# A change to a kernel

A Trainium2 kernel in Tile for eight cores. Each change is traced through the code before it is run; then its result is given, and at the end why.

## The inputs

From the reference program:

~~~python
kernel_name = 'mk_adj_resnorm_d2_adj_r2_54deed'
~~~

The reference program's inputs, by name, type and shape, before any split over the cores:

~~~text
x: bfloat16 [4096, 256]
adj: bfloat16 [4096, 4096]
L0_gnn_W: bfloat16 [256, 256]
L0_gnn_b: bfloat16 [256]
L1_gnn_W_sa: bfloat16 [256, 256]
L1_gnn_a_sa: bfloat16 [1, 512]
L1_gnn_W_gcnb: bfloat16 [256, 256]
L1_gnn_b_gcnb: bfloat16 [256]
L1_gnn_Wa: bfloat16 [1, 512]
L1_gnn_ba: bfloat16 [1]
L1_gnn_Wb: bfloat16 [1, 512]
L1_gnn_bb: bfloat16 [1]
~~~

## The kernel

This version passes the check below. Lines that stand in the diff are not repeated here, as marked.

~~~python
# ... lines 1 to 14 stand in the diff
    x, adj = ins["x"], ins["adj"]
    with ExitStack() as st:
# ... lines 17 to 31 stand in the diff
            return t
        def load_b(name, row, n):
# ... lines 34 to 56 stand in the diff
        nc.gpsimd.affine_select(out=ident[:], in_=ones[:], compare_op=A.is_equal, fill=0.0, base=0,
                                pattern=[[-1, 128]], channel_multiplier=1)
        onesF = sb.tile([128, 128], F32, name="onesF")
# ... lines 60 to 109 stand in the diff
                    j = wk.tile([128, 256], F32, name="junk")
                    nc.vector.scalar_tensor_tensor(out=j[:], in0=Wsa[:, c, :], scalar=1.0,
                                                   in1=aB[:, s * 256:(s + 1) * 256], op0=A.mult, op1=A.mult,
                                                   accum_out=vcol[:, c, s:s + 1])
                    dv = wk.tile([128, 128], F32, name="dv")
                    nc.vector.tensor_scalar(out=dv[:], in0=identF[:], scalar1=vcol[:, c, s:s + 1],
# ... lines 116 to 286 stand in the diff
~~~

## The check

Each version is built for the chip and then run in the instruction-level simulator with its race detector on. The run must end, and the outputs must be finite and agree with the reference within bounds. A version can fail by a data race, a semaphore race, a deadlock, NaN or inf, wrong values, a read of memory that it has not written, or a refusal by the build. The simulator fills memory that was never written with NaN and refuses most reads of bytes that still belong to an earlier tile. Tile gives a tile its slot at its first write; tiles of one tag take their slots in the order in which the code first writes them, while other ready work may be reordered; a deadlock over slots is found when the kernel is built.

## Change 1, to the kernel above

~~~diff
--- before.py
+++ after.py
@@ -1,14 +1,15 @@
 from contextlib import ExitStack
+import concourse.bass as bass
 import concourse.tile as tile
 from concourse import mybir
 F32 = mybir.dt.float32
 BF = mybir.dt.bfloat16
 A = mybir.AluOpType
 AF = mybir.ActivationFunctionType
+ET = mybir.EngineType
 GROUPS = [list(range(8))]
 def input_shard_spec():
-    rows = ("core_a", "core_b", "hbm")
-    return {"x": (rows, None), "adj": (rows, None)}
+    return {"adj": (("core_a", "core_b", "hbm"), None)}
 def kernel(tc, ins, outs):
     nc = tc.nc
     out = outs[0]
@@ -17,15 +18,17 @@
         sb = st.enter_context(tc.sbuf_pool(name="sb", bufs=1))
         wk = st.enter_context(tc.sbuf_pool(name="wk", bufs=2))
         ps = st.enter_context(tc.psum_pool(name="ps", bufs=2))
-        xg = sb.tile([128, 8, 4, 256], BF, name="xg")
         x1g = [sb.tile([128, 8, 2, 130], F32, name=f"x1g{h}") for h in range(2)]
         og = [sb.tile([128, 8, 256], BF, name=f"og{b}") for b in range(4)]
         nat = [sb.tile([128, 4096], BF, name=f"nat{b}") for b in range(4)]
+        xa = [sb.tile([128, 8, 256], BF, name=f"xa{b}") for b in range(4)]
         xo = sb.tile([128, 4, 256], BF, name="xo")
-        nc.sync.dma_start(out=nat[0][:], in_=adj[0:128, :])
-        nc.sync.dma_start(out=xo[:], in_=x.rearrange("(b p) f -> p b f", p=128))
-        for b in range(1, 4):
-            nc.sync.dma_start(out=nat[b][:], in_=adj[b * 128:(b + 1) * 128, :])
+        xv = x.rearrange("(r b p) f -> b p r f", r=8, b=4, p=128)
+        def load_adj(b, pieces):
+            w = 4096 // pieces
+            for k in range(pieces):
+                nc.sync.dma_start(out=nat[b][:, k * w:(k + 1) * w],
+                                  in_=adj[b * 128:(b + 1) * 128, k * w:(k + 1) * w])
         def load_w(name, ap):
             t = sb.tile([128, 2, 256], BF, name=name)
             nc.sync.dma_start(out=t[:], in_=ap.rearrange("(c p) f -> p c f", p=128))
@@ -34,23 +37,34 @@
             t = sb.tile([128, n], BF, name=name)
             nc.sync.dma_start(out=t[:], in_=row[:].partition_broadcast(128))
             return t
-        W0 = load_w("W0", ins["L0_gnn_W"])
-        b0 = load_b("b0", ins["L0_gnn_b"], 256)
-        Wsa = load_w("Wsa", ins["L1_gnn_W_sa"])
-        aB = load_b("aB", ins["L1_gnn_a_sa"][0, :], 512)
-        waB = load_b("waB", ins["L1_gnn_Wa"][0, :], 512)
-        wbB = load_b("wbB", ins["L1_gnn_Wb"][0, :], 512)
-        baB = load_b("baB", ins["L1_gnn_ba"], 1)
-        bbB = load_b("bbB", ins["L1_gnn_bb"], 1)
-        Wg = load_w("Wg", ins["L1_gnn_W_gcnb"])
-        wsaL = load_b("wsaL", ins["L1_gnn_W_sa"][255, :], 256)
-        wgL = load_b("wgL", ins["L1_gnn_W_gcnb"][255, :], 256)
-        bg = sb.tile([1, 256], BF, name="bg")
-        nc.sync.dma_start(out=bg[:], in_=ins["L1_gnn_b_gcnb"].rearrange("(o f) -> o f", o=1))
-        wcol = sb.tile([128, 2, 2], BF, name="wcol")
-        for k, nm in enumerate(("L1_gnn_Wa", "L1_gnn_Wb")):
-            nc.sync.dma_start(out=wcol[:, k, :], in_=ins[nm][0, 0:256].rearrange("(c p) -> p c", p=128),
-                              )
+        with tc.manual_schedule(engines={ET.SP}):
+            load_adj(0, 4)
+            load_adj(1, 2)
+            for b in range(4):
+                nc.sync.dma_start(out=xa[b][:], in_=xv[b])
+            load_adj(2, 2)
+            pid = nc.sync.partition_id()
+            nc.sync.dma_start(out=xo[:], in_=x[bass.ds(pid * 512, 512), :].rearrange("(b p) f -> p b f", p=128))
+            W0 = load_w("W0", ins["L0_gnn_W"])
+            b0 = load_b("b0", ins["L0_gnn_b"], 256)
+            Wsa = load_w("Wsa", ins["L1_gnn_W_sa"])
+            aB = load_b("aB", ins["L1_gnn_a_sa"][0, :], 512)
+            load_adj(3, 2)
+            Wg = load_w("Wg", ins["L1_gnn_W_gcnb"])
+            wgL = load_b("wgL", ins["L1_gnn_W_gcnb"][255, :], 256)
+            wsaL = load_b("wsaL", ins["L1_gnn_W_sa"][255, :], 256)
+            waB = load_b("waB", ins["L1_gnn_Wa"][0, :], 512)
+            wbB = load_b("wbB", ins["L1_gnn_Wb"][0, :], 512)
+            bab = sb.tile([128, 2], BF, name="bab")
+            nc.sync.dma_start(out=bab[:, 0:1], in_=ins["L1_gnn_ba"][:].partition_broadcast(128))
+            nc.sync.dma_start(out=bab[:, 1:2], in_=ins["L1_gnn_bb"][:].partition_broadcast(128))
+            bg = sb.tile([1, 256], BF, name="bg")
+            nc.sync.dma_start(out=bg[:], in_=ins["L1_gnn_b_gcnb"].rearrange("(o f) -> o f", o=1))
+            wcol = sb.tile([128, 2, 2], BF, name="wcol")
+            for k, nm in enumerate(("L1_gnn_Wa", "L1_gnn_Wb")):
+                nc.sync.dma_start(out=wcol[:, k, :], in_=ins[nm][0, 0:256].rearrange("(c p) -> p c", p=128))
+        zw = sb.tile([128, 512], BF, name="zw")
+        nc.vector.memset(zw[:], 0.0)
         ones = sb.tile([128, 128], BF, name="ones")
         nc.gpsimd.memset(ones[:], 1.0)
         ident = sb.tile([128, 128], BF, name="ident")
@@ -60,50 +74,70 @@
         nc.gpsimd.memset(onesF[:], 1.0)
         identF = sb.tile([128, 128], F32, name="identF")
         nc.gpsimd.tensor_copy(out=identF[:], in_=ident[:])
-        mhalf = sb.tile([128, 4], F32, name="mhalf")
+        mhalf = sb.tile([128, 1], F32, name="mhalf")
         nc.gpsimd.memset(mhalf[:], -0.5)
-        with tc.collective(replica_groups=GROUPS, sems=10,
-                           shared_outs=[t[:] for t in (xg, *x1g, *og)]) as cc:
-            def gather(k, dst, src):
-                pat = "R p f -> S p R f" if len(src.shape) == 2 else "R p b f -> S p R b f"
-                inc = cc.remote_dma_broadcast_einops(dst, src, remote_sem=cc.sems[k], repeat=pat)
-                cc.wait_inc(cc.sems[k], inc, acquire=[dst])
-            gather(0, xg[:], xo[:])
-            adjT = sb.tile([128, 32, 512], BF, name="adjT")
-            mask = sb.tile([128, 32, 512], BF, name="mask")
-            deg = sb.tile([128, 4], F32, name="deg")
-            dinv = sb.tile([128, 4], F32, name="dinv")
-            degp = sb.tile([128, 4], F32, name="degp")
-            Dd = sb.tile([128, 4, 128], BF, name="Dd")
-            Ds = sb.tile([128, 4, 128], BF, name="Ds")
-            ev = [0]
-            def transposes(b):
-                for g in range(4):
-                    tp = ps.tile([128, 8, 128], BF, name="tp", tag="tp", bufs=2)
-                    for k in range(8):
-                        nc.tensor.transpose(tp[:, k, :], nat[b][:, (g * 8 + k) * 128:(g * 8 + k + 1) * 128], ident[:])
-                    dst = adjT[:, g * 8:(g + 1) * 8, b * 128:(b + 1) * 128]
-                    if ev[0] % 3 == 2:
-                        nc.vector.tensor_copy(out=dst, in_=tp[:])
-                    else:
-                        nc.scalar.copy(out=dst, in_=tp[:])
-                    ev[0] += 1
-            for b in range(4):
-                with tc.high_priority():
-                    nc.vector.tensor_scalar(out=mask[:, b * 8:(b + 1) * 8, :].rearrange("p k i -> p (k i)"), in0=nat[b][:], scalar1=0.0, scalar2=0.0,
-                                            op0=A.not_equal, op1=A.add, accum_out=deg[:, b:b + 1])
-                    nc.vector.tensor_scalar(out=deg[:, b:b + 1], in0=deg[:, b:b + 1], scalar1=1.0,
-                                            scalar2=None, op0=A.max)
-                    nc.vector.reciprocal(out=dinv[:, b:b + 1], in_=deg[:, b:b + 1])
-                nc.vector.tensor_scalar(out=degp[:, b:b + 1], in0=deg[:, b:b + 1], scalar1=1.0,
-                                        scalar2=None, op0=A.add)
-                nc.vector.tensor_scalar(out=Dd[:, b, :], in0=ident[:], scalar1=degp[:, b:b + 1],
-                                        scalar2=None, op0=A.mult)
-                nc.vector.tensor_scalar(out=Ds[:, b, :], in0=ident[:], scalar1=deg[:, b:b + 1],
-                                        scalar2=None, op0=A.mult)
-                transposes(b)
-            vcol = sb.tile([128, 2, 2], F32, name="vcol")
-            vB = [sb.tile([128, 256], F32, name=f"vB{s}") for s in range(2)]
+        pl = [sb.tile([128, 2, 130], F32, name=f"pl{h}") for h in range(2)]
+        for h in range(2):
+            nc.gpsimd.memset(pl[h][:].bitcast(BF)[:, :, 255:256], 1.0)
+        Wsap = sb.tile([128, 2, 257], BF, name="Wsap")
+        nc.gpsimd.memset(Wsap[:, 0, 256:257], 0.0)
+        nc.gpsimd.tensor_copy(out=Wsap[:, 1, 256:257], in_=ident[:, 127:128])
+        adjT = sb.tile([128, 32, 512], BF, name="adjT")
+        mask = sb.tile([128, 32, 512], BF, name="mask")
+        deg = sb.tile([128, 4], F32, name="deg")
+        rdeg = sb.tile([128, 4], F32, name="rdeg")
+        degp = sb.tile([128, 4], F32, name="degp")
+        Dd = sb.tile([128, 4, 128], BF, name="Dd")
+        Ds = sb.tile([128, 4, 128], BF, name="Ds")
+        vcol = sb.tile([128, 2, 2], F32, name="vcol")
+        vB = [sb.tile([128, 256], F32, name=f"vB{s}") for s in range(2)]
+        Wgp = sb.tile([128, 2, 258], BF, name="Wgp")
+        x1 = sb.tile([128, 4, 256], BF, name="x1")
+        sl = sb.tile([128, 4], F32, name="sl")
+        pp = sb.tile([128, 4], F32, name="pp")
+        cab = sb.tile([128, 4, 2], F32, name="cab")
+        U = sb.tile([128, 4, 256], F32, name="U")
+        ev = [0]
+        def transposes(b):
+            for g in range(4):
+                tp = ps.tile([128, 8, 128], BF, name="tp", tag="tp", bufs=2)
+                for k in range(8):
+                    nc.tensor.transpose(tp[:, k, :], nat[b][:, (g * 8 + k) * 128:(g * 8 + k + 1) * 128], ident[:])
+                dst = adjT[:, g * 8:(g + 1) * 8, b * 128:(b + 1) * 128]
+                if ev[0] % 3 == 2:
+                    nc.vector.tensor_copy(out=dst, in_=tp[:])
+                else:
+                    nc.scalar.copy(out=dst, in_=tp[:])
+                ev[0] += 1
+        def degrees(b):
+            nc.vector.tensor_scalar(out=mask[:, b * 8:(b + 1) * 8, :].rearrange("p k i -> p (k i)"),
+                                    in0=nat[b][:], scalar1=0.0, scalar2=0.0,
+                                    op0=A.not_equal, op1=A.add, accum_out=deg[:, b:b + 1])
+            nc.vector.tensor_scalar(out=deg[:, b:b + 1], in0=deg[:, b:b + 1], scalar1=1.0,
+                                    scalar2=None, op0=A.max)
+            nc.vector.reciprocal(out=rdeg[:, b:b + 1], in_=deg[:, b:b + 1])
+            nc.vector.tensor_scalar(out=degp[:, b:b + 1], in0=deg[:, b:b + 1], scalar1=1.0,
+                                    scalar2=None, op0=A.add)
+            nc.vector.tensor_scalar(out=Dd[:, b, :], in0=ident[:], scalar1=degp[:, b:b + 1],
+                                    scalar2=None, op0=A.mult)
+            nc.vector.tensor_scalar(out=Ds[:, b, :], in0=ident[:], scalar1=deg[:, b:b + 1],
+                                    scalar2=None, op0=A.mult)
+        def layer0_agg(h):
+            agg = ps.tile([128, 2, 256], F32, name="agg", tag="agg", bufs=2)
+            for jb in range(4):
+                for r in range(8):
+                    for fb in range(2):
+                        nc.tensor.matmul(agg[:, fb, :], lhsT=xa[jb][:, r, fb * 128:(fb + 1) * 128],
+                                         rhs=adjT[:, r * 4 + jb, h * 256:(h + 1) * 256],
+                                         start=(jb == 0 and r == 0 and fb == 0), stop=False,
+                                         skip_group_check=True)
+            for fb in range(2):
+                for q in range(2):
+                    b = 2 * h + q
+                    nc.tensor.matmul(agg[:, fb, q * 128:(q + 1) * 128], lhsT=xo[:, b, fb * 128:(fb + 1) * 128],
+                                     rhs=Dd[:, b, :], start=False, stop=True, skip_group_check=True)
+            return agg
+        def v_vectors():
             for s in range(2):
                 pv = ps.tile([128, 256], F32, name="pv", tag="pj", bufs=3)
                 for c in range(2):
@@ -116,171 +150,214 @@
                                             scalar2=None, op0=A.mult)
                     nc.tensor.matmul(pv[:, c * 128:(c + 1) * 128], lhsT=onesF[:], rhs=dv[:], start=True, stop=True)
                 nc.vector.tensor_copy(out=vB[s][:], in_=pv[:])
-            Wsap = sb.tile([128, 2, 257], BF, name="Wsap")
-            Wgp = sb.tile([128, 2, 258], BF, name="Wgp")
-            nc.gpsimd.memset(Wsap[:, 0, 256:257], 0.0)
-            nc.gpsimd.tensor_copy(out=Wsap[:, 1, 256:257], in_=ident[:, 127:128])
+                m6 = wk.tile([128, 6], F32, name="v6")
+                m2 = wk.tile([128, 2], F32, name="v2")
+                nc.vector.bn_stats(out=m6[:], in_=vB[s][:])
+                nc.vector.bn_aggr(out=m2[:], in_=m6[:])
+                nc.vector.tensor_scalar(out=vB[s][:], in0=vB[s][:], scalar1=m2[:, 0:1], scalar2=None,
+                                        op0=A.subtract)
+        def derived_weights():
             for c in range(2):
                 nc.vector.tensor_tensor(out=Wsap[:, c, 0:256], in0=Wsa[:, c, :], in1=wsaL[:], op=A.subtract)
                 nc.vector.tensor_tensor(out=Wgp[:, c, 0:256], in0=Wg[:, c, :], in1=wgL[:], op=A.subtract)
                 for k, wB in enumerate((waB, wbB)):
                     nc.vector.tensor_tensor(out=Wgp[:, c, 256 + k:257 + k], in0=wcol[:, k, c:c + 1],
                                             in1=wB[:, 255:256], op=A.subtract)
-            x1 = sb.tile([128, 4, 256], BF, name="x1")
-            pl = [sb.tile([128, 2, 130], F32, name=f"pl{h}") for h in range(2)]
-            for h in range(2):
-                nc.gpsimd.memset(pl[h][:].bitcast(BF)[:, :, 255:256], 1.0)
-            sl = sb.tile([128, 4], F32, name="sl")
-            pp = sb.tile([128, 4], F32, name="pp")
-            cab = sb.tile([128, 4, 2], F32, name="cab")
+        def stats(u):
+            s6 = wk.tile([128, 6], F32, name="s6")
+            mv = wk.tile([128, 2], F32, name="mv", bufs=4)
+            rs = wk.tile([128, 1], F32, name="rs", bufs=4)
+            nc.vector.bn_stats(out=s6[:], in_=u)
+            nc.vector.bn_aggr(out=mv[:], in_=s6[:])
+            nc.vector.tensor_scalar(out=rs[:], in0=mv[:, 1:2], scalar1=1e-5, scalar2=None, op0=A.add)
+            nc.gpsimd.tensor_tensor(out=rs[:], in0=rs[:], in1=mhalf[:], op=A.pow)
+            return mv, rs
+        def dot(dst, a, wB):
+            j = wk.tile([128, 256], F32, name="junk")
+            nc.vector.scalar_tensor_tensor(out=j[:], in0=a, scalar=1.0, in1=wB,
+                                           op0=A.mult, op1=A.mult, accum_out=dst)
+        def norm(dst, u, mv, rs):
+            nc.vector.tensor_scalar(out=dst, in0=u, scalar1=mv[:, 0:1], scalar2=rs[:],
+                                    op0=A.subtract, op1=A.mult)
+        def layer0_rows(h, agg):
+            aT = wk.tile([128, 2, 256], BF, name="aT")
+            sts = []
+            for q in range(2):
+                b = 2 * h + q
+                cs = slice(q * 128, (q + 1) * 128)
+                (nc.scalar.copy if q == 0 else nc.vector.tensor_copy)(out=aT[:, :, cs], in_=agg[:, :, cs])
+                P = ps.tile([128, 256], F32, name="P", tag="pj", bufs=3)
+                nc.tensor.matmul(P[:], lhsT=Ds[:, b, :], rhs=b0[:], start=True, stop=False)
+                for c in range(2):
+                    nc.tensor.matmul(P[:], lhsT=aT[:, c, cs], rhs=W0[:, c, :], start=False, stop=(c == 1))
+                y = wk.tile([128, 256], F32, name="y")
+                nc.scalar.activation(out=y[:], in_=P[:], func=AF.Relu, scale=rdeg[:, b:b + 1])
+                nc.vector.tensor_tensor(out=U[:, b, :], in0=y[:], in1=xo[:, b, :], op=A.add)
+                sts.append(stats(U[:, b, :]))
+            for q in range(2):
+                b = 2 * h + q
+                mv, rs = sts[q]
+                sd = wk.tile([128, 1], F32, name="sd")
+                dot(sd[:], U[:, b, :], vB[1][:])
+                norm(pl[h][:, q, :].bitcast(BF)[:, 0:255], U[:, b, 0:255], mv, rs)
+                nc.vector.tensor_scalar(out=pl[h][:, q, 129:130], in0=sd[:], scalar1=rs[:], scalar2=-0.99,
+                                        op0=A.mult, op1=A.mult)
+                nc.scalar.activation(out=pl[h][:, q, 128:129], in_=pl[h][:, q, 129:130], func=AF.Exp,
+                                     scale=0.01 / 0.99)
+            return sts
+        def layer0_after(h, sts):
+            for q in range(2):
+                b = 2 * h + q
+                mv, rs = sts[q]
+                dot(sl[:, b:b + 1], U[:, b, :], vB[0][:])
+                nc.vector.tensor_scalar(out=sl[:, b:b + 1], in0=sl[:, b:b + 1], scalar1=rs[:], scalar2=None,
+                                        op0=A.mult)
+                dl = wk.tile([128, 128], F32, name="dv")
+                nc.vector.tensor_scalar(out=dl[:], in0=identF[:], scalar1=sl[:, b:b + 1], scalar2=None, op0=A.mult)
+                nc.tensor.matmul(slb[:, b * 128:(b + 1) * 128], lhsT=onesF[:], rhs=dl[:], start=True, stop=True)
+                nc.scalar.activation(out=pp[:, b:b + 1], in_=sl[:, b:b + 1], func=AF.Exp, scale=-0.01)
+        def own_terms(h, sts):
+            for q in range(2):
+                b = 2 * h + q
+                norm(x1[:, b, :], U[:, b, :], *sts[q])
+                dot(cab[:, b, 0:1], x1[:, b, :], waB[:, 256:512])
+                dot(cab[:, b, 1:2], x1[:, b, :], wbB[:, 256:512])
+                nc.vector.tensor_tensor(out=cab[:, b, :], in0=cab[:, b, :], in1=bab[:], op=A.add)
+        def edge_weights(h, ih):
+            ics = slice(ih * 256, (ih + 1) * 256)
+            for r in range(8):
+                for q in range(2):
+                    blk = r * 4 + 2 * h + q
+                    fl = x1g[h][:, r, q, 128:130]
+                    E = wk.tile([128, 256], BF, name="E", bufs=4)
+                    nc.scalar.activation(out=E[:], in_=slb[:, ics], func=AF.Exp, scale=-0.99, bias=fl[:, 1:2])
+                    nc.vector.tensor_tensor(out=mask[:, blk, ics], in0=E[:], in1=mask[:, blk, ics], op=A.min)
+                    if ih == 0:
+                        nc.vector.tensor_scalar(out=xa[2 * h + q][:, r, :],
+                                                in0=x1g[h][:, r, q, :].bitcast(BF)[:, 0:256], scalar1=fl[:, 0:1],
+                                                scalar2=None, op0=A.mult)
+        def agg_b(h):
+            for r in range(8):
+                for q in range(2):
+                    blk = r * 4 + 2 * h + q
+                    for c in range(2):
+                        nc.tensor.matmul(TB[c][:], lhsT=x1g[h][:, r, q, :].bitcast(BF)[:, c * 128:(c + 1) * 128],
+                                         rhs=adjT[:, blk, :], start=(h == 0 and r == 0 and q == 0),
+                                         stop=(h == 1 and r == 7 and q == 1))
+        def agg_a(t, h, lo, n):
+            for r in range(8):
+                for q in range(2):
+                    blk = r * 4 + 2 * h + q
+                    for c in range(2):
+                        nc.tensor.matmul(t[:, c, :], lhsT=xa[2 * h + q][:, r, c * 128:(c + 1) * 128],
+                                         rhs=mask[:, blk, lo * 128:(lo + n) * 128],
+                                         start=(h == 0 and r == 0 and q == 0 and c == 0),
+                                         stop=(h == 1 and r == 7 and q == 1), skip_group_check=True)
+        bT = sb.tile([128, 2, 512], BF, name="bT")
+        att = sb.tile([128, 4, 2], F32, name="att")
+        zb = sb.tile([128, 4, 256], F32, name="zb")
+        def rows_b(b):
+            cs = slice(b * 128, (b + 1) * 128)
+            P = ps.tile([128, 258], F32, name="Pb", tag="pj", bufs=3)
+            for c in range(2):
+                nc.tensor.matmul(P[:], lhsT=bT[:, c, cs], rhs=Wgp[:, c, :], start=(c == 0), stop=False,
+                                 skip_group_check=True)
+            nc.tensor.matmul(P[:, 0:256], lhsT=ones[0:1, :], rhs=bg[:], start=False, stop=True,
+                             skip_group_check=True)
+            nc.vector.tensor_tensor(out=att[:, b, :], in0=P[:, 256:258], in1=cab[:, b, :], op=A.add)
+            nc.scalar.activation(out=att[:, b, :], in_=att[:, b, :], func=AF.Tanh, scale=0.5)
+            nc.vector.tensor_scalar(out=att[:, b, :], in0=att[:, b, :], scalar1=0.5, scalar2=0.5,
+                                    op0=A.mult, op1=A.add)
+            nc.vector.tensor_scalar(out=zb[:, b, :], in0=P[:, 0:256], scalar1=att[:, b, 1:2], scalar2=None,
+                                    op0=A.mult)
+            nc.vector.tensor_tensor(out=att[:, b, 0:1], in0=att[:, b, 0:1], in1=pp[:, b:b + 1], op=A.mult)
+        aT1 = sb.tile([128, 2, 512], BF, name="aT1")
+        x2 = sb.tile([128, 4, 256], BF, name="x2")
+        outv = out.rearrange("(r b p) f -> b p r f", r=8, b=4, p=128)
+        def finish_rows(b, t, ts):
+            cs = slice(b * 128, (b + 1) * 128)
+            nc.scalar.copy(out=aT1[:, 0, cs], in_=t[:, 0, ts])
+            nc.vector.tensor_copy(out=aT1[:, 1, cs], in_=t[:, 1, ts])
+            P = ps.tile([128, 257], F32, name="Pa", tag="pj", bufs=3)
+            for c in range(2):
+                nc.tensor.matmul(P[:], lhsT=aT1[:, c, cs], rhs=Wsap[:, c, :], start=(c == 0), stop=(c == 1))
+            den = wk.tile([128, 1], F32, name="den")
+            nc.vector.tensor_scalar(out=den[:], in0=P[:, 256:257], scalar1=pp[:, b:b + 1], scalar2=1e-5,
+                                    op0=A.mult, op1=A.add)
+            nc.vector.reciprocal(out=den[:], in_=den[:])
+            nc.vector.tensor_tensor(out=den[:], in0=den[:], in1=att[:, b, 0:1], op=A.mult)
+            z = wk.tile([128, 256], F32, name="z")
+            nc.vector.scalar_tensor_tensor(out=z[:], in0=P[:, 0:256], scalar=den[:], in1=zb[:, b, :],
+                                           op0=A.mult, op1=A.add)
+            t1 = wk.tile([128, 256], F32, name="t1")
+            nc.scalar.activation(out=t1[:], in_=z[:], func=AF.Tanh, scale=0.5)
+            u = wk.tile([128, 256], F32, name="u")
+            nc.vector.scalar_tensor_tensor(out=u[:], in0=t1[:], scalar=0.5, in1=x1[:, b, :],
+                                           op0=A.mult, op1=A.add)
+            mv, rs = stats(u[:])
+            norm(x2[:, b, :], u[:], mv, rs)
+        with tc.collective(replica_groups=GROUPS, sems=6,
+                           shared_outs=[t[:] for t in (*x1g, *og)]) as cc, \
+                tc.manual_schedule(engines={ET.PE, ET.Pool}):
+            def gather(k, dst, src):
+                pat = "R p f -> S p R f" if len(src.shape) == 2 else "R p b f -> S p R b f"
+                inc = cc.remote_dma_broadcast_einops(dst, src, remote_sem=cc.sems[k], repeat=pat)
+                cc.wait_inc(cc.sems[k], inc, acquire=[dst])
+            def send_rows(b):
+                gather(2 + b, og[b][:], x2[:, b, :])
+                nc.sync.dma_start(out=outv[b], in_=og[b][:])
+            pw = ps.tile([128, 512], F32, name="pw", tag="slb", bufs=1)
+            for k in range(8):
+                nc.tensor.matmul(pw[:], lhsT=zw[:, 0:128], rhs=zw[:], start=True, stop=True)
             slb = ps.tile([128, 512], F32, name="slb", tag="slb", bufs=1)
-            def layernorm(u, dsts):
-                s6 = wk.tile([128, 6], F32, name="s6")
-                mv = wk.tile([128, 2], F32, name="mv")
-                rs = wk.tile([128, 1], F32, name="rs")
-                nc.vector.bn_stats(out=s6[:], in_=u[:])
-                nc.vector.bn_aggr(out=mv[:], in_=s6[:])
-                nc.vector.tensor_scalar(out=rs[:], in0=mv[:, 1:2], scalar1=1e-5, scalar2=None, op0=A.add)
-                nc.gpsimd.tensor_tensor(out=rs[:], in0=rs[:], in1=mhalf[:, 0:1], op=A.pow)
-                for dst, n in dsts:
-                    nc.vector.tensor_scalar(out=dst, in0=u[:, 0:n], scalar1=mv[:, 0:1], scalar2=rs[:],
-                                            op0=A.subtract, op1=A.mult)
-            for h in range(2):
-                agg = ps.tile([128, 2, 256], F32, name="agg", tag="agg", bufs=2)
-                for fb in range(2):
-                    for q in range(2):
-                        b = 2 * h + q
-                        nc.tensor.matmul(agg[:, fb, q * 128:(q + 1) * 128], lhsT=xo[:, b, fb * 128:(fb + 1) * 128],
-                                         rhs=Dd[:, b, :], start=(fb == 0 and q == 0), stop=False, skip_group_check=True)
-                for jb in range(4):
-                    for r in range(8):
-                        for fb in range(2):
-                            nc.tensor.matmul(agg[:, fb, :], lhsT=xg[:, r, jb, fb * 128:(fb + 1) * 128],
-                                             rhs=adjT[:, r * 4 + jb, h * 256:(h + 1) * 256],
-                                             start=False, stop=(jb == 3 and r == 7), skip_group_check=True)
-                aT = wk.tile([128, 2, 256], BF, name="aT")
-                for q in range(2):
-                    b = 2 * h + q
-                    cs = slice(q * 128, (q + 1) * 128)
-                    nc.scalar.copy(out=aT[:, :, cs], in_=agg[:, :, cs])
-                    P = ps.tile([128, 256], F32, name="P", tag="pj", bufs=3)
-                    nc.tensor.matmul(P[:], lhsT=Ds[:, b, :], rhs=b0[:], start=True, stop=False)
-                    for c in range(2):
-                        nc.tensor.matmul(P[:], lhsT=aT[:, c, cs], rhs=W0[:, c, :], start=False, stop=(c == 1))
-                    y = wk.tile([128, 256], F32, name="y")
-                    nc.scalar.activation(out=y[:], in_=P[:], func=AF.Relu, scale=dinv[:, b:b + 1])
-                    u = wk.tile([128, 256], F32, name="u")
-                    nc.vector.tensor_tensor(out=u[:], in0=y[:], in1=xo[:, b, :], op=A.add)
-                    layernorm(u, [(x1[:, b, :], 256), (pl[h][:, q, :].bitcast(BF)[:, 0:255], 255)])
-                    def dot(dst, wB):
-                        j = wk.tile([128, 256], F32, name="junk")
-                        nc.vector.scalar_tensor_tensor(out=j[:], in0=x1[:, b, :], scalar=1.0, in1=wB,
-                                                       op0=A.mult, op1=A.mult, accum_out=dst)
-                    sr = wk.tile([128, 1], F32, name="sr")
-                    dot(sr[:], vB[1][:])
-                    plf = pl[h][:, q, 128:130]
-                    nc.scalar.activation(out=plf[:, 0:1], in_=sr[:], func=AF.Exp, scale=-0.01)
-                    nc.vector.tensor_scalar(out=plf[:, 1:2], in0=sr[:], scalar1=-0.99, scalar2=None, op0=A.mult)
-                gather(4 + h, x1g[h][:], pl[h][:])
-                for q in range(2):
-                    b = 2 * h + q
-                    def dot(dst, wB):
-                        j = wk.tile([128, 256], F32, name="junk")
-                        nc.vector.scalar_tensor_tensor(out=j[:], in0=x1[:, b, :], scalar=1.0, in1=wB,
-                                                       op0=A.mult, op1=A.mult, accum_out=dst)
-                    dot(sl[:, b:b + 1], vB[0][:])
-                    dot(cab[:, b, 0:1], waB[:, 256:512])
-                    dot(cab[:, b, 1:2], wbB[:, 256:512])
-                    nc.vector.tensor_tensor(out=cab[:, b, 0:1], in0=cab[:, b, 0:1], in1=baB[:], op=A.add)
-                    nc.vector.tensor_tensor(out=cab[:, b, 1:2], in0=cab[:, b, 1:2], in1=bbB[:], op=A.add)
-                    nc.scalar.activation(out=pp[:, b:b + 1], in_=sl[:, b:b + 1], func=AF.Exp, scale=-0.01)
-                    dl = wk.tile([128, 128], F32, name="dv")
-                    nc.vector.tensor_scalar(out=dl[:], in0=identF[:], scalar1=sl[:, b:b + 1], scalar2=None, op0=A.mult)
-                    nc.tensor.matmul(slb[:, b * 128:(b + 1) * 128], lhsT=onesF[:], rhs=dl[:], start=True, stop=True)
+            transposes(0)
+            transposes(1)
+            degrees(0)
+            degrees(1)
+            agg0 = layer0_agg(0)
+            transposes(2)
+            v_vectors()
+            s0 = layer0_rows(0, agg0)
+            gather(0, x1g[0][:], pl[0][:])
+            transposes(3)
+            degrees(2)
+            degrees(3)
+            agg1 = layer0_agg(1)
+            layer0_after(0, s0)
+            TB = [ps.tile([128, 512], F32, name=f"TB{c}", tag="tp", bufs=2) for c in range(2)]
             for g in range(4):
                 nc.vector.tensor_scalar(out=mask[:, g * 8:(g + 1) * 8, :], in0=adjT[:, g * 8:(g + 1) * 8, :],
                                         scalar1=0.0, scalar2=None, op0=A.not_equal)
-            for h in range(2):
-                for r in range(8):
-                    for q in range(2):
-                        blk = r * 4 + 2 * h + q
-                        src = x1g[h][:, r, q, :].bitcast(BF)
-                        fl = x1g[h][:, r, q, 128:130]
-                        E = wk.tile([128, 512], BF, name="E", bufs=4)
-                        nc.scalar.activation(out=E[:], in_=slb[:], func=AF.Exp, scale=-0.99, bias=fl[:, 1:2])
-                        nc.vector.tensor_tensor(out=mask[:, blk, :], in0=E[:], in1=mask[:, blk, :], op=A.min)
-                        nc.vector.tensor_scalar(out=xg[:, r, 2 * h + q, :], in0=src[:, 0:256], scalar1=fl[:, 0:1],
-                                                scalar2=None, op0=A.mult)
-            TB = [ps.tile([128, 512], F32, name=f"TB{c}", tag="tp", bufs=2) for c in range(2)]
-            for h in range(2):
-                for r in range(8):
-                    for q in range(2):
-                        blk = r * 4 + 2 * h + q
-                        for c in range(2):
-                            nc.tensor.matmul(TB[c][:], lhsT=x1g[h][:, r, q, :].bitcast(BF)[:, c * 128:(c + 1) * 128],
-                                             rhs=adjT[:, blk, :], start=(h == 0 and r == 0 and q == 0),
-                                             stop=(h == 1 and r == 7 and q == 1))
-            bT = sb.tile([128, 2, 512], BF, name="bT")
+            s1 = layer0_rows(1, agg1)
+            gather(1, x1g[1][:], pl[1][:])
+            edge_weights(0, 0)
+            agg_b(0)
+            layer0_after(1, s1)
+            ta0 = ps.tile([128, 2, 256], F32, name="ta0", tag="agg", bufs=2)
+            agg_a(ta0, 0, 0, 2)
+            edge_weights(0, 1)
+            derived_weights()
+            own_terms(0, s0)
+            own_terms(1, s1)
+            agg_b(1)
+            edge_weights(1, 0)
             for c in range(2):
                 nc.scalar.copy(out=bT[:, c, :], in_=TB[c][:])
-            att = sb.tile([128, 4, 2], F32, name="att")
-            zb = sb.tile([128, 4, 256], F32, name="zb")
+            agg_a(ta0, 1, 0, 2)
+            edge_weights(1, 1)
             for b in range(4):
-                cs = slice(b * 128, (b + 1) * 128)
-                P = ps.tile([128, 258], F32, name="Pb", tag="pj", bufs=3)
-                for c in range(2):
-                    nc.tensor.matmul(P[:], lhsT=bT[:, c, cs], rhs=Wgp[:, c, :], start=(c == 0), stop=False,
-                                     skip_group_check=True)
-                nc.tensor.matmul(P[:, 0:256], lhsT=ones[0:1, :], rhs=bg[:], start=False, stop=True,
-                                 skip_group_check=True)
-                nc.vector.tensor_tensor(out=att[:, b, :], in0=P[:, 256:258], in1=cab[:, b, :], op=A.add)
-                nc.scalar.activation(out=att[:, b, :], in_=att[:, b, :], func=AF.Tanh, scale=0.5)
-                nc.vector.tensor_scalar(out=att[:, b, :], in0=att[:, b, :], scalar1=0.5, scalar2=0.5,
-                                        op0=A.mult, op1=A.add)
-                nc.vector.tensor_scalar(out=zb[:, b, :], in0=P[:, 0:256], scalar1=att[:, b, 1:2], scalar2=None,
-                                        op0=A.mult)
-                nc.vector.tensor_tensor(out=att[:, b, 0:1], in0=att[:, b, 0:1], in1=pp[:, b:b + 1], op=A.mult)
-            TA = [ps.tile([128, 512], F32, name=f"TA{c}", tag="agg", bufs=2) for c in range(2)]
-            for r in range(8):
-                for q in range(2):
-                    blk = r * 4 + q
-                    for c in range(2):
-                        nc.tensor.matmul(TA[c][:], lhsT=xg[:, r, q, c * 128:(c + 1) * 128], rhs=mask[:, blk, :],
-                                         start=(r == 0 and q == 0), stop=False, skip_group_check=True)
-            aT1 = sb.tile([128, 2, 512], BF, name="aT1")
-            x2 = sb.tile([128, 4, 256], BF, name="x2")
-            outv = out.rearrange("(r b p) f -> b p r f", r=8, b=4, p=128)
-            def finish_rows(b):
-                cs = slice(b * 128, (b + 1) * 128)
-                nc.scalar.copy(out=aT1[:, 0, cs], in_=TA[0][:, cs])
-                nc.vector.tensor_copy(out=aT1[:, 1, cs], in_=TA[1][:, cs])
-                P = ps.tile([128, 257], F32, name="Pa", tag="pj", bufs=3)
-                for c in range(2):
-                    nc.tensor.matmul(P[:], lhsT=aT1[:, c, cs], rhs=Wsap[:, c, :], start=(c == 0), stop=(c == 1))
-                den = wk.tile([128, 1], F32, name="den")
-                nc.vector.tensor_scalar(out=den[:], in0=P[:, 256:257], scalar1=pp[:, b:b + 1], scalar2=1e-5,
-                                        op0=A.mult, op1=A.add)
-                nc.vector.reciprocal(out=den[:], in_=den[:])
-                nc.vector.tensor_tensor(out=den[:], in0=den[:], in1=att[:, b, 0:1], op=A.mult)
-                z = wk.tile([128, 256], F32, name="z")
-                nc.vector.scalar_tensor_tensor(out=z[:], in0=P[:, 0:256], scalar=den[:], in1=zb[:, b, :],
-                                               op0=A.mult, op1=A.add)
-                t = wk.tile([128, 256], F32, name="t")
-                nc.scalar.activation(out=t[:], in_=z[:], func=AF.Tanh, scale=0.5)
-                u = wk.tile([128, 256], F32, name="u")
-                nc.vector.scalar_tensor_tensor(out=u[:], in0=t[:], scalar=0.5, in1=x1[:, b, :],
-                                               op0=A.mult, op1=A.add)
-                layernorm(u, [(x2[:, b, :], 256)])
-                gather(6 + b, og[b][:], x2[:, b, :])
-                nc.sync.dma_start(out=outv[b], in_=og[b][:])
-            for lo, n in ((0, 2), (2, 1), (3, 1)):
-                cs = slice(lo * 128, (lo + n) * 128)
-                for r in range(8):
-                    for q in range(2):
-                        blk = r * 4 + 2 + q
-                        for c in range(2):
-                            nc.tensor.matmul(TA[c][:, cs], lhsT=xg[:, r, 2 + q, c * 128:(c + 1) * 128],
-                                             rhs=mask[:, blk, cs], start=False, stop=(r == 7 and q == 1),
-                                             skip_group_check=True)
-                for b in range(lo, lo + n):
-                    finish_rows(b)
+                rows_b(b)
+            ta2 = ps.tile([128, 2, 128], F32, name="ta2", tag="agg", bufs=2)
+            ta3 = ps.tile([128, 2, 128], F32, name="ta3", tag="tp", bufs=2)
+            finish_rows(0, ta0, slice(0, 128))
+            send_rows(0)
+            agg_a(ta2, 0, 2, 1)
+            finish_rows(1, ta0, slice(128, 256))
+            send_rows(1)
+            agg_a(ta3, 0, 3, 1)
+            agg_a(ta2, 1, 2, 1)
+            finish_rows(2, ta2, slice(0, 128))
+            send_rows(2)
+            agg_a(ta3, 1, 3, 1)
+            finish_rows(3, ta3, slice(0, 128))
+            send_rows(3)
~~~

### Trace

1. The hunks in order.
- Header: `bass` and `ET` are imported, and `x` leaves the shard spec.
- Loads: `xg` goes, `xa[0..3]` arrive, and `adj` is loaded in column pieces. `xo` is sliced by `partition_id`. `baB`/`bbB` become `bab`. SP is scheduled manually.
- Constants: `zw` and `U` are new, `mhalf` shrinks to `[128,1]`, and `pl` and `Wsap` move up. `dinv` becomes `rdeg`.
- Helpers: layer 0, `vB` centring, `stats`/`dot`/`norm`, `edge_weights` in column halves, and `agg_a` with tiles `ta0`, `ta2`, `ta3`.
- Main: semaphores go from 10 to 6. PE and Pool are scheduled manually. `pw` shares tag `slb`, and the phases are reordered.

2. Does replicated `x` reach the right bytes? `xv` maps row `r*512+b*128+p` to `xa[b][p,r,:]`. For r=0,b=0 these are rows 0..127; for r=3,b=2, rows 1792..1919; for r=7,b=3, rows 3968..4095. The old gathered `xg[:, r, jb]` held the same rows. `adjT` block `r*4+jb` holds columns `(r*4+jb)*128` onward, so the contraction matches. `xo` reads `pid*512` through `pid*512+511`, with a maximum of 4095, inside 4096 rows. It needs pid to equal the rank of the adjacency shard. The order inside `partition_id` is not printed, but the group is `range(8)` and the old gather used the same rank order. No printed line contradicts it.

3. Are the DMA pieces complete? `load_adj(0,4)` writes 0:1024 through 3072:4096; the others write two pieces of 2048. All four `nat` tiles are full. `bab` gets both columns before `own_terms`, and `wcol` both k. All bytes are written under the names that read them.

4. PSUM banks: tags tp 2, agg 2, pj 3 and slb 1 make 8. `[128,2,256]` F32 is 2048 bytes, and eight 128-column bf16 transposes are also 2048 bytes. Nothing crosses a bank.

5. Does layer 0 accumulation lose a half? `start` is set only at jb=0,r=0,fb=0. The Trainium skill's PSUM page says this clears the whole bank's bits, so fb=1 at r=0 meets clear bits and overwrites. Every later trip, such as jb=2,r=4, adds. The `Dd` products come last with `start=False`, onto set bits. The order of the sum changed, but its terms did not.

6. The same question for `agg_a`: start is at h=0,r=0,q=0,c=0 only. For `ta0`, c=1 overwrites and h=1 adds much later. Matmuls between the two parts go to TB, never that bank. `ta2` and `ta3` have partial groups open together, but one has tag agg and the other tp: different banks. The groups survive.

7. Can manual PE order deadlock on a slot?
- agg: agg0, agg1, ta0, ta2. `ta0` needs agg0's readers, the `aT` copies of `layer0_rows(0)`, whose PE inputs are earlier. `ta2` needs agg1's copies, also earlier.
- tp: sixteen transpose tiles, TB0, TB1, ta3. TB waits for the last copies. `ta3` waits for the `bT` copies, which need only `agg_b(1)`, earlier in PE order.
- slb: `pw` is written eight times and never read. `slb` follows on PE.
- pj: pv twice, four P, four Pb, four Pa. Each reader depends on earlier PE work.
No edge points forward.

8. SBUF slots held long: `mv` and `rs` have four buffers. s0 takes two and s1 two; s0's live until `own_terms(0, s0)` and s1's until `own_terms(1, s1)`. The fifth is in `finish_rows(0)`, coded after it. `own_terms` needs `U`, `mv`, `rs`, weights and `bab`, not the fifth tile. `dv` (2 buffers) serves v_vectors four times and then `dl`, each consumed by one matmul already reachable. `aT` has one tile per h. No cycle.

9. Pool order: two `pow`, gather 0 with its wait, two `pow`, gather 1 with its wait, then pow and gather per block. Could every core wait before sending? Each send's input precedes its wait: `pl[0]` uses only the first two pows, `pl[1]` the next two. All cores run the same order, so send 0 is issued everywhere before wait 0. Semaphores 0, 1 and 2..5 are distinct and fit `sems=6`. Destinations `x1g` and `og` have no earlier reader or writer.

10. Is `xa` overwritten too soon? `edge_weights(0,0)` writes `xa[0]`, `xa[1]`; `edge_weights(1,0)` writes `xa[2]`, `xa[3]`. Both stand after `layer0_agg(1)`, the last reader of x there, and Tile's tracking orders write after read. `agg_a(ta0,0,0,2)` then reads the scaled values; `agg_a(ta0,1,...)` follows `edge_weights(1,0)`.

11. `mask`: `degrees` uses 8-block stretches as scratch, b=3 covering blocks 24..31. The four `not_equal` instructions follow all four degrees and transposes. ih=0 edits columns 0:256 and ih=1 256:512, each block once: r=0,q=0,h=0 is block 0; r=7,q=1,h=1 is block 31. Columns 256:384 and 384:512 for h=0 are edited before `agg_a(ta2,0,2,1)` and `agg_a(ta3,0,3,1)`; for h=1 likewise.

12. `slb`: columns 0:256 come from `layer0_after(0)`, before `edge_weights(0,0)`. Columns 256:512 come from `layer0_after(1)`, before `edge_weights(0,1)`. The second writes share a bank with ACT reads. Tile orders the bank pair, and `start=True` clears bits, not the first half's data.

13. Algebra of centring: sum U·(v−mean v) equals sum (U−mean U)·v, and times `rs` this is the old dot on x1, without bf16 rounding. Slot 129 is −0.99s, and exp(0.01/0.99 · −0.99s) is exp(−0.01s), as before. `sl` is scaled by `rs` before `dl` and `pp`. Columns 0:255 of `pl` are normalised and 255 is the memset 1.0. `x1` is written in `own_terms`, before `finish_rows`.

14. Operands: Pool touches only SBUF. DVE takes one PSUM input in `att`, `zb` and `z`. Matmul widths are at most 512.

15. SBUF: xa 16384, nat, adjT and mask 32768 each, og 16384, x1g 16640 give 147712. Other fixed tiles are about 35 KiB and wk about 16 KiB, near 196 KiB against 208.

16. The riskiest new access is the dynamic `xo` load, supported by the rank order of step 2; next is manual PE order, closed by the slot chains of step 7. No printed fault remains, so a pass is forecast, with residual doubt in how the builder treats manual schedules and `partition_id`.

Verdict before the run: it passes the check (chance of passing: 80 in 100).

### Result

The version passed the check.

## Why change 1 passed

A near version read memory that it had not written, or went out of bounds:

~~~text
concourse.bass_interp.WorkerFailure: Worker process crashed during simulation: 1 (exit code 1), 2 (exit code 1), 3 (exit code 1), 4 (exit code 1), 5 (exit code 1), 6 (exit code 1), 7 (exit code 1), 8 (exit code 1)
Worker 1 raised RuntimeError: Attempt to read data for sbuf tensor vB1_192 (id: 51) accessed memory that's uninitialized
(The other workers' errors are in this exception's `raised`, and on stderr.)
~~~

From that version to this one:

~~~diff
--- before.py
+++ after.py
@@ -317,6 +317,6 @@
             agg0 = layer0_agg(0)
             transposes(2)
+            v_vectors()
             s0 = layer0_rows(0, agg0)
-            v_vectors()
             gather(0, x1g[0][:], pl[0][:])
             transposes(3)
~~~

The easiest place to break was the order of `v_vectors()` and `layer0_rows(0, agg0)`. `layer0_rows` contains `dot(sd[:], U[:, b, :], vB[1][:])`, and `vB` is filled only inside `v_vectors`, by `nc.vector.tensor_copy(out=vB[s][:], in_=pv[:])` and the centring after it. The `sb.tile` line that names `vB` writes nothing.

In this version `v_vectors()` stands before `s0 = layer0_rows(0, agg0)`, so each read of `vB[1]` follows its write in the code, and Tile has a write to make the read wait for. The later reads of `vB[0]` in `layer0_after` are covered too.

The near version differs only in having `v_vectors()` after `layer0_rows(0, agg0)`. There the dot comes first in the traced code, so nothing makes it wait for a write that comes later. The simulator stopped on "sbuf tensor vB1_192", which is `vB[1]`, as uninitialized. Dependencies follow the order in which the code issues accesses; that rule comes from the Tile notes' access history, and the message agrees. The manual schedules name only SP, PE and Pool, so they add no edge from a later Vector write to an earlier Vector read.

On a chip. No chip run of this version is shown, and a pass in the simulator leaves that open.

The trace in hindsight. The forecast was right, but no step asked who writes `vB` before its first read; step 13 checked only the algebra of centring. The place where the near version broke was therefore left open.

Step 9 is false: "Could every core wait before sending?" is answered from Pool order and "wait 0", but `cc.wait_inc` here executes nothing and holds no engine; later accesses to `dst` wait. Its conclusion stands.

Step 14 is true but incomplete: "DVE takes one PSUM input in `att`, `zb` and `z`" leaves out `den` and the Vector copies out of `tp`, `pv`, `agg` and `t`, which also read PSUM, one input each.

Steps 2 and 16 rested on the unprinted rank order of `partition_id`; the pass settles that for the simulator only. It also settles the doubt over the manual schedule.

To carry over. When a change turns inline code into helpers called in a new sequence, list for each helper the tiles it reads and check that the helper which writes them is called earlier, since the tile's declaration writes nothing.
